# A change to a kernel

A Trainium2 kernel in Tile for eight cores. Each change is traced through the code before it is run; then its result is given, and at the end why.

## The inputs

From the reference program:

~~~python
kernel_name = 'mk_prb_d1_jaxref_r8_01c802'
~~~

The reference program's inputs, by name, type and shape, before any split over the cores:

~~~text
L0_attn_x: bfloat16 [32, 256, 128]
L0_attn_wq: bfloat16 [128, 1024]
L0_attn_wk: bfloat16 [128, 256]
L0_attn_wv: bfloat16 [128, 256]
L0_attn_wr: bfloat16 [128, 64]
L0_attn_wo: bfloat16 [1024, 128]
L0_ffn_Win: bfloat16 [128, 64]
L0_ffn_bin_: bfloat16 [64]
L0_ffn_W1: bfloat16 [64, 16]
L0_ffn_b1: bfloat16 [64, 16]
L0_ffn_W2: bfloat16 [64, 16]
L0_ffn_b2: bfloat16 [64]
L0_ffn_Wout: bfloat16 [64, 128]
L0_ffn_bout: bfloat16 [128]
~~~

## The kernel

This version passes the check below. Lines that stand in the diff are not repeated here, as marked.

~~~python
# ... lines 1 to 3 stand in the diff
import concourse.tile as tile
from concourse import mybir
BF = mybir.dt.bfloat16
F32 = mybir.dt.float32
ACT = mybir.ActivationFunctionType
ALU = mybir.AluOpType
AX = mybir.AxisListType
NB = 4
# ... lines 12 to 143 stand in the diff
            L = pp.tile([128, 128, 4], F32, name="L")
            DVE.tensor_copy(L[:].rearrange("p a n -> p (a n)"), lp[:].rearrange("p a n -> p (a n)"))
            g0 = pp.tile([128, 128, 3], F32, name="g0")
            g1 = pp.tile([128, 128, 2], F32, name="g1")
            g2 = pp.tile([128, 128, 1], F32, name="g2")
            DVE.tensor_tensor(out=g0[:], in0=L[:, :, 0:1].broadcast_to([128, 128, 3]), in1=L[:, :, 1:4], op=ALU.is_ge)
            DVE.tensor_tensor(out=g1[:], in0=L[:, :, 1:2].broadcast_to([128, 128, 2]), in1=L[:, :, 2:4], op=ALU.is_ge)
            DVE.tensor_tensor(out=g2[:], in0=L[:, :, 2:3], in1=L[:, :, 3:4], op=ALU.is_ge)
            M = pp.tile([128, 128, 4], BF, name="M")
            u = pp.tile([128, 4, 128], F32, name="u")
            G01, G02, G03 = (g0[:, :, i] for i in range(3))
            G12, G13 = (g1[:, :, i] for i in range(2))
            G23 = g2[:, :, 0]
            stt = DVE.scalar_tensor_tensor
            stt(out=u[:, 0], in0=G01, scalar=-2.0, in1=G02, op0=ALU.add, op1=ALU.add)
            stt(out=M[:, :, 0], in0=G03, scalar=-1.0, in1=u[:, 0], op0=ALU.mult, op1=ALU.is_le)
            stt(out=u[:, 1], in0=G12, scalar=-1.0, in1=G13, op0=ALU.add, op1=ALU.add)
            DVE.tensor_tensor(out=M[:, :, 1], in0=G01, in1=u[:, 1], op=ALU.is_le)
            DVE.tensor_tensor(out=u[:, 2], in0=G02, in1=G12, op=ALU.add)
            DVE.tensor_tensor(out=M[:, :, 2], in0=G23, in1=u[:, 2], op=ALU.is_ge)
            stt(out=u[:, 3], in0=G03, scalar=-1.0, in1=G13, op0=ALU.add, op1=ALU.add)
            stt(out=M[:, :, 3], in0=G23, scalar=-1.0, in1=u[:, 3], op0=ALU.mult, op1=ALU.is_ge)
            po = pq.tile([128, NBLK, 64], F32, tag="rt", name="po", bufs=2)
            PE.matmul(po[:].rearrange("p a n -> p (a n)"), upper, M[:].rearrange("p a n -> p (a n)"), start=True, stop=False, skip_group_check=True)
            Mv = M[:].rearrange("p (b t h) n -> p b t (h n)", b=NB, t=2)
            pov = po[:].rearrange("p (b t) n -> p b t n", t=2)
            PE.matmul(pov[:, :, 1, :], onesm, Mv[:, :, 0, :], start=False, stop=True, skip_group_check=True)
            m4 = M[:].rearrange("p (k h) n -> p k h n", k=NBLK)
            m0, m1, m2, m3 = (m4[:, :, :, i] for i in range(4))
            OA = TM[:, :, 0]
            OB = TM[:, :, 1]
            DVE.tensor_copy(OA[:, :, :, 0], m0)
            DVE.tensor_tensor(out=OA[:, :, :, 1], in0=m1, in1=m0, op=ALU.is_gt)
            DVE.tensor_tensor(out=OA[:, :, :, 2], in0=m2, in1=m3, op=ALU.mult)
# ... lines 178 to 222 stand in the diff
                DVE.tensor_scalar(
# ... lines 224 to 250 stand in the diff
                for jb in range(4):
# ... lines 252 to 302 stand in the diff
        with contextlib.ExitStack() as ms:
            rp_ = ms.enter_context(tc.sbuf_pool(name="rope", bufs=2))
            kp = ms.enter_context(tc.sbuf_pool(name="qkr", bufs=2))
            ppool = ms.enter_context(tc.sbuf_pool(name="pp", bufs=12))
            yp = ms.enter_context(tc.sbuf_pool(name="yn", bufs=2))
            hp = ms.enter_context(tc.sbuf_pool(name="ffh", bufs=2))
            op_ = ms.enter_context(tc.sbuf_pool(name="outp", bufs=2))
# ... lines 310 to 346 stand in the diff
            yTss = {}
# ... lines 348 to 378 stand in the diff
            def tri_mul(j, k):
                pt = PT[j, k]
# ... lines 381 to 389 stand in the diff
                P = [PT[j, k] for k in range(5)]
                Y = yq.tile([128, 2, 512], F32, name="Y")
                Ys[j, hh] = Y
                big, small = [], []
                for s in range(2):
                    for t in range(2):
                        p0, p1, p2 = P[t], P[2 + t], P[4]
                        big += [(0, s, p0, s * 256, 0), (1, s, p0, s * 256 + 128, 0), (1, s, p1, s * 192 + 64, 1),
                                (1, s, p2, t * 256 + s * 128, 2)]
                        small += [(0, s, p1, s * 192, 1), (1, s, p1, 384 + s * 64, 3)]
                allm = [(x, 128) for x in big] + [(x, 64) for x in small]
                for n, ((ib, s, pt, c0, jb), wd) in enumerate(allm):
                    for g in range(2):
                        rows = slice(64 * g, 64 * g + 64)
                        yc = (ib * 2 + s) * 65
                        PE.matmul(
                            Y[128 - wd : 128, g, yc : yc + 65], pt[rows, hh, c0 : c0 + wd], V[rows, b, jb, m, :],
                            start=(n == 0), stop=(n == len(allm) - 1), skip_group_check=True,
                            tile_position=(64 * g, 128 - wd),
                        )
            def norm(j, hh):
                b, m, rp = steps[j]
                h = 2 * rp + hh
                Yv = Ys[j, hh][:, :, 0:260].rearrange("p g (a c) -> p g a c", c=65)
                rl = yp.tile([128, 2, 2, 2], F32, name="rl")
                DVE.reciprocal(rl[:].rearrange("p g a s -> p g (a s)"), Yv[:, :, :, 64])
                wv_ = W[:, 2 * b : 2 * b + 2, :, 8 * m + h : 8 * m + h + 5 : 4].rearrange("p a s g -> p g a s")
                DVE.tensor_tensor(out=rl[:], in0=rl[:], in1=wv_, op=ALU.mult)
                YN = yp.tile([128, 4, 2, 64], BF, name="YN")
                DVE.tensor_tensor(
                    out=YN[:].rearrange("p a g d -> p g a d"), in0=Yv[:, :, :, 0:64],
                    in1=rl[:].rearrange("p g a s -> p g (a s)").unsqueeze(3).broadcast_to([128, 2, 4, 64]), op=ALU.mult,
                )
                YNs[j, hh] = YN
            def T(j, hh):
                b, m, rp = steps[j]
                h = 2 * rp + hh
                YN = YNs[j, hh]
                if m == 0 and rp == 0 and hh == 0:
                    yTss[b] = yp.tile([128, 8, 256], BF, name="yTs")
                yT = mq.tile([128, 256], F32, name="yT", tag="m")
                for ib in range(2):
                    for s in range(2):
                        PE.matmul(
                            yT[:, ib * 128 : ib * 128 + 128], YN[:, ib * 2 + s].rearrange("p g d -> p (g d)"), ident,
                            start=(ib == 0 and s == 0), stop=(ib == 1 and s == 1), skip_group_check=True,
                        )
                SC.copy(yTss[b][:, m * 4 + h, :], yT[:])
            def ffn(b, c2):
                if c2 == 0:
                    Hs[b] = hp.tile([128, 8, 256], BF, name="H")
                H = Hs[b]
                hq = mq.tile([128, 2, 256], F32, name="hq", tag="m")
                for c in range(2):
                    cc = c2 * 2 + c
                    PE.matmul(hq[:, c], wex[:, cc * 128 : cc * 128 + 128], xnT[:, b * 256 : b * 256 + 256], start=(c == 0), stop=(c == 1), skip_group_check=True)
                for c in range(2):
                    cc = c2 * 2 + c
                    DVE.tensor_scalar(out=H[:, cc, :], in0=hq[:, c], scalar1=fb[:, cc : cc + 1], scalar2=0.0, op0=ALU.add, op1=ALU.max)
            def finish(b):
                H, yTs = Hs[b], yTss[b]
                o = mq.tile([128, 2, 128], F32, name="o", tag="m")
                n = 0
                for c in range(16):
                    for ib in range(2):
                        lw = (H[:, c] if c < 8 else yTs[:, c - 8])[:, ib * 128 : ib * 128 + 128]
                        rw = wo2[:, c, :] if c < 8 else wo[:, c - 8, :]
                        PE.matmul(o[:, ib], lw, rw, start=(n == 0), stop=(n == 31), skip_group_check=True)
                        n += 1
                ob = op_.tile([128, 256], BF, name="ob", tag="ob", bufs=4)
                DVE.tensor_tensor(
                    out=ob[:].rearrange("p (a e) -> p a e", a=2), in0=o[:], in1=xb[:, 2 * b : 2 * b + 2, :], op=ALU.add
                )
                ev = op_.tile([128, 8, 256], BF, name="ev", tag="ev", bufs=2)
                with tc.collective(replica_groups=[list(range(8))], shared_outs=[ev[:]], sems=1) as cc:
                    (recv,) = cc.sems
                    cc.remote_dma_broadcast_einops(ev[:], ob[:], remote_sem=recv, repeat="R p f -> S p R f")
                    cc.wait_inc(recv, 16, acquire=[ev[:]])
                ov = out.rearrange("(r b) (t p) e -> b t p r e", b=NB, p=128)
                for t in range(2):
                    nc.sync.dma_start(out=ov[b, t], in_=ev[:, :, t * 128 : t * 128 + 128])
# ... lines 471 to 485 stand in the diff
                    if k == 0 and j > 0:
                        tri_mul(j - 1, 4)
                    if j < NS and k > 0:
                        tri_mul(j, k - 1)
                    if mul:
                        mul.pop(0)()
                    if k == 0 and j > 1:
                        T(j - 2, 1)
                        if (j - 2) % 4 == 3:
                            finish((j - 2) // 4)
                    if j > 0:
                        if k == 1:
                            PV(j - 1, 0)
                            norm(j - 1, 0)
                        if k == 2:
                            T(j - 1, 0)
                        if k == 3:
                            PV(j - 1, 1)
                            norm(j - 1, 1)
                    if k == 4 and j < NS:
                        ffn(j // 4, j % 4)
            T(NS - 1, 1)
            finish(NB - 1)
~~~

## The check

Each version is built for the chip and then run in the instruction-level simulator with its race detector on. The run must end, and the outputs must be finite and agree with the reference within bounds. A version can fail by a data race, a semaphore race, a deadlock, NaN or inf, wrong values, a read of memory that it has not written, or a refusal by the build. The simulator fills memory that was never written with NaN and refuses most reads of bytes that still belong to an earlier tile. Tile gives a tile its slot at its first write; tiles of one tag take their slots in the order in which the code first writes them, while other ready work may be reordered; a deadlock over slots is found when the kernel is built. The race detector takes semaphore waits and drains, with what follows from them, as order. Queue order serves between TensorE's matmuls and transposes, except in the row-tile case below; on another engine it does not order a compute instruction's write after an earlier compute instruction's read, whatever the distance. It also counts as data races, when nothing orders them, two engines on one PSUM bank and 32-partition quadrant, reads included; two matmuls from different row tiles of one tiling mode into one bank and quadrant; and two Pool instructions in which different Q7 cores both read or both write the same 16 partitions, the cores being counted from each operand's start partition. A wait on an engine's compute instruction covers its earlier compute instructions. Most reads of SBUF or PSUM bytes last written under another tensor's name are refused, padding included.

## Change 1, to the kernel above

~~~diff
--- before.py
+++ after.py
@@ -1,3 +1,4 @@
+import contextlib
 import numpy as np
 import ml_dtypes
 import concourse.bass as bass
@@ -12,132 +13,153 @@
 NBLK = 8
 BIG = 1.0e30
 MAGIC = 12582912.0
+KN = 69
+KC = 128 - KN
 def input_shard_spec():
     return {"L0_attn_x": (("core_a", "core_b", "hbm"), None, None)}
 def _bf(a):
     return np.asarray(a, dtype=np.float32).astype(ml_dtypes.bfloat16)
+NMAT = 17
 def _consts():
     ident = np.eye(128, dtype=np.float32)
     k = np.arange(128)
     upper = (k[:, None] < k[None, :]).astype(np.float32)
     ones = np.ones((128, 128), np.float32)
-    tri = ((k % 64)[:, None] <= np.arange(64)[None, :]).astype(np.float32)
     theta = (1.0 / 10000.0 ** (np.arange(0, 64, 2, dtype=np.float32) / np.float32(64))) / (2 * np.pi)
     theta = theta.astype(np.float32)
     hi = _bf(theta).astype(np.float32)
     mid = _bf(theta - hi).astype(np.float32)
     lo = _bf(theta - hi - mid).astype(np.float32)
-    angs = np.zeros((128, 128), np.float32)
-    angc = np.zeros((128, 128), np.float32)
-    for h in range(4):
-        c = slice(h * 32, h * 32 + 32)
-        for r, v in ((4, hi), (5, mid), (6, lo)):
-            angs[h * 32 + r, c] = v
-            angc[h * 32 + r, c] = v
-        angc[h * 32 + 7, c] = 0.25
-    mats = np.concatenate([ident, -ident, upper, ones, angs, angc, tri], axis=1)
+    ang = np.zeros((2, 4, 128, 128), np.float32)
+    wrap = np.zeros((2, 2, 128, 128), np.float32)
+    for h in range(16):
+        for tb in range(2):
+            for r, v in ((5, hi), (6, mid), (7, lo)):
+                ang[tb, h // 4, h * 8 + r, (h % 4) * 32 : (h % 4) * 32 + 32] = v
+                wrap[tb, h // 8, h * 8 + r, (h % 8) * 16 : (h % 8) * 16 + 16] = v[:16]
+            if tb == 1:
+                ang[tb, h // 4, h * 8 : h * 8 + 4, (h % 4) * 32 : (h % 4) * 32 + 32] = 0.25
+                wrap[tb, h // 8, h * 8 : h * 8 + 4, (h % 8) * 16 : (h % 8) * 16 + 16] = 0.25
+    nsel = np.zeros((2, 128, 128), np.float32)
+    for h in range(8):
+        for f in range(16):
+            nsel[h // 4, h * 16 + f, (h % 4) * 32 + f] = -1.0
+    tri4 = ((k % 64)[:, None] <= np.arange(KC, KC + 4)[None, :]).astype(np.float32)
+    mats = np.concatenate(
+        [ident, upper, ones] + [nsel[g] for g in range(2)] + [ang[t, q] for t in range(2) for q in range(4)]
+        + [wrap[t, m] for t in range(2) for m in range(2)] + [tri4], axis=1)
     km = np.zeros((128, 2), np.float32)
-    for h in range(4):
-        km[h * 32 : h * 32 + 4, 0] = BIG
-        km[h * 32 : h * 32 + 4, 1] = -BIG
-        km[h * 32 + 8 : h * 32 + 11, 1] = 1.0
-    return _bf(mats), km
+    for h in range(16):
+        km[h * 8 : h * 8 + 4, 0] = BIG
+        km[h * 8 : h * 8 + 4, 1] = -BIG
+        km[h * 8 + 4, 1] = 1.0
+    i = np.arange(512) % 64
+    r = np.arange(KC)
+    causal = np.concatenate(
+        [(i[None, :] == r[:, None]).astype(np.float32), -BIG * (i[None, :] > r[:, None])], axis=1)
+    return _bf(mats), km, _bf(causal)
 def kernel(tc, ins, outs):
     nc = tc.nc
     PE, DVE, POOL, SC = nc.tensor, nc.vector, nc.gpsimd, nc.scalar
     out = outs[0]
     x_d = ins["L0_attn_x"]
-    mats_np, km_np = _consts()
+    mats_np, km_np, causal_np = _consts()
     mats_d = nc.inline_tensor(mats_np, name="mats_c")
     km_d = nc.inline_tensor(km_np, name="km_c")
-    import contextlib
+    causal_d = nc.inline_tensor(causal_np, name="causal_c")
     with contextlib.ExitStack() as es:
         cp = es.enter_context(tc.sbuf_pool(name="cst", bufs=1))
-        mats = cp.tile([128, 6 * 128 + 64], BF, name="mats")
+        dp = es.enter_context(tc.tile_pool(name="dr", bufs=1, space=bass.MemoryType.DRAM))
+        mats = cp.tile([128, NMAT * 128 + 4], BF, name="mats")
         kmc = cp.tile([128, 2], F32, name="kmc")
         x_sb = cp.tile([128, NBLK, 128], BF, name="x_sb")
-        wq = cp.tile([128, 1024], BF, name="wq")
-        wk = cp.tile([128, 256], BF, name="wk")
         wv = cp.tile([128, 256], BF, name="wv")
-        wr = cp.tile([128, 64], BF, name="wr")
         wo = cp.tile([128, 8, 128], BF, name="wo")
         wex = cp.tile([128, 1024], BF, name="wex")
         wo2 = cp.tile([128, 8, 128], BF, name="wo2")
         fb = cp.tile([128, 8], F32, name="fb")
         xb = cp.tile([128, NBLK, 128], F32, name="xb")
         xnT = cp.tile([128, 1024], BF, name="xnT")
-        X1 = cp.tile([128, 4, NB, 2, 256], BF, name="X1")
-        X2 = cp.tile([128, 4, NB, 2, 256], BF, name="X2")
+        X1 = cp.tile([128, 4, 2, 1024], BF, name="X1")
+        X2 = cp.tile([128, 4, 2, 1024], BF, name="X2")
         CT = cp.tile([128, 16, 512], BF, name="CT")
         ST = cp.tile([128, 16, 512], BF, name="ST")
-        QM = cp.tile([128, 16, 512], BF, name="QM")
-        KM = cp.tile([128, 16, 512], BF, name="KM")
+        CQK = cp.tile([128, NB, 2, 512], BF, name="CQK")
+        QK = [cp.tile([128, 8, 1024], BF, name=f"QK{i}") for i in range(2)]
         V = cp.tile([128, NB, 4, 2, 65], BF, name="V")
         W = cp.tile([128, NBLK, 2, 16], F32, name="W")
-        nc.sync.dma_start(out=x_sb[:], in_=x_d.rearrange("b (t p) e -> p (b t) e", p=128))
-        nc.scalar.dma_start(out=mats[:], in_=mats_d[:, :])
+        kd = dp.tile([2, 128, 1024], BF, name="kd")
+        cd = [dp.tile([128, 1024], BF, name=f"cd{b}") for b in range(NB)]
+        ps = contextlib.ExitStack()
+        pp = ps.enter_context(tc.sbuf_pool(name="pro", bufs=1))
+        pp2 = ps.enter_context(tc.sbuf_pool(name="pro2", bufs=2))
+        pq = ps.enter_context(tc.psum_pool(name="prq", bufs=1))
+        wq = pp.tile([128, 1024], BF, name="wq")
+        wk = pp.tile([128, 256], BF, name="wk")
+        wr = pp.tile([128, 64], BF, name="wr")
+        xv = x_d.rearrange("b (t p) e -> p (b t) e", p=128)
+        nc.sync.dma_start(out=x_sb[:], in_=xv)
+        nc.scalar.dma_start(out=mats[:, 0:384], in_=mats_d[:, 0:384])
         nc.sync.dma_start(out=wr[:], in_=ins["L0_attn_wr"][:, :])
-        nc.scalar.dma_start(out=kmc[:], in_=km_d[:, :])
+        nc.sync.dma_start(out=wk[:], in_=ins["L0_attn_wk"][:, :])
         nc.sync.dma_start(out=wq[:], in_=ins["L0_attn_wq"][:, :])
-        nc.scalar.dma_start(out=wk[:], in_=ins["L0_attn_wk"][:, :])
-        nc.scalar.dma_start(out=wv[:], in_=ins["L0_attn_wv"][:, :])
-        wo_v = ins["L0_attn_wo"].rearrange("(m p h d) e -> p d m h e", m=2, p=2, h=4)
-        wqr = cp.tile([128, 4, 2, 4, 32], BF, name="wqr")
-        wkr = cp.tile([128, 4, 2, 4, 32], BF, name="wkr")
-        for p in range(2):
-            for m in range(2):
-                nc.sync.dma_start(
-                    out=wo[64 * p : 64 * p + 64, 4 * m : 4 * m + 4, :], in_=wo_v[p][:, m]
-                )
-        ident = mats[:, 0:128]
-        nident = mats[:, 128:256]
-        upper = mats[:, 256:384]
-        onesm = mats[:, 384:512]
-        angs = mats[:, 512:640]
-        angc = mats[:, 640:768]
-        tri = mats[:, 768:832]
+        nc.sync.dma_start(out=wv[:], in_=ins["L0_attn_wv"][:, :])
+        nc.sync.dma_start(out=mats[:, 384:], in_=mats_d[:, 384:])
+        nc.sync.dma_start(out=kmc[:], in_=km_d[:, :])
+        K1 = pp.tile([128, 2, 1024], BF, name="K1")
+        wqr = pp.tile([128, 4, 2, 128], BF, name="wqr")
+        wkr = pp.tile([128, 2, 128], BF, name="wkr")
+        def mat(i):
+            return mats[:, i * 128 : i * 128 + 128]
+        ident, upper, onesm = mat(0), mat(1), mat(2)
+        nsel = [mat(3 + g) for g in range(2)]
+        ang = [[mat(5 + 4 * t + q) for q in range(4)] for t in range(2)]
+        wrap = [[mat(13 + 2 * t + m) for m in range(2)] for t in range(2)]
+        tri4 = mats[:, NMAT * 128 : NMAT * 128 + 4]
         def unit_cols(k):
             if k < 2:
                 return [(k, 0, 0, 256, 0)]
             if k < 4:
                 return [(k - 2, 1, 0, 192, 64), (k - 2, 3, 384, 64, 192)]
             return [(0, 2, 0, 128, 128), (1, 2, 256, 128, 128)]
-        with contextlib.ExitStack() as ps:
-            pp = ps.enter_context(tc.sbuf_pool(name="pro", bufs=1))
-            pp2 = ps.enter_context(tc.sbuf_pool(name="pro2", bufs=2))
-            pq = ps.enter_context(tc.psum_pool(name="prq", bufs=1))
-            TM = pp.tile([128, NBLK, 2, 16, 32], BF, name="TM")
+        with ps:
+            TM = pp.tile([128, NBLK, 2, 16, 8], BF, name="TM")
+            POOL.tensor_copy(wkr[:].rearrange("p f (g d) -> p g f d", g=4), wk[:].rearrange("p (g f d) -> p g f d", g=4, f=2))
+            for q in range(4):
+                POOL.tensor_copy(
+                    wqr[:, q].rearrange("p f (h d) -> p f h d", h=4),
+                    wq[:].rearrange("p (g h f d) -> p g f h d", g=4, h=4, f=2)[:, q],
+                )
             POOL.memset(TM[:].rearrange("p a b c d -> p (a b c d)"), 0.0)
             xnl = pp.tile([128, 1024], BF, name="xnl")
             st = pp.tile([128, NBLK, 6], F32, name="st")
             mv = pp.tile([128, NBLK, 2], F32, name="mv")
+            rs = pp.tile([128, NBLK], F32, name="rs")
+            nb_ = pp.tile([128, NBLK], F32, name="nb_")
             for t in range(NBLK):
                 DVE.bn_stats(st[:, t, :], x_sb[:, t, :])
+            for t in range(NBLK):
                 DVE.bn_aggr(mv[:, t, :], st[:, t, :])
-            ve = pp.tile([128, NBLK], F32, name="ve")
-            rs = pp.tile([128, NBLK], F32, name="rs")
-            DVE.tensor_scalar(out=ve[:], in0=mv[:, :, 1], scalar1=1e-5, scalar2=None, op0=ALU.add)
-            DVE.reciprocal(ve[:], ve[:])
-            SC.activation(rs[:], ve[:], ACT.Sqrt)
+            POOL.tensor_scalar(out=rs[:], in0=mv[:, :, 1], scalar1=1e-5, scalar2=-0.5, op0=ALU.add, op1=ALU.pow)
+            DVE.scalar_tensor_tensor(out=nb_[:], in0=mv[:, :, 0], scalar=-1.0, in1=rs[:], op0=ALU.mult, op1=ALU.mult)
             xnf = pp.tile([128, NBLK, 128], F32, name="xnf")
             xhi = pp.tile([128, NBLK, 128], BF, name="xhi")
             xlo = pp.tile([128, NBLK, 128], BF, name="xlo")
             for t in range(NBLK):
+                SC.activation(xhi[:, t, :], x_sb[:, t, :], ACT.Identity, scale=rs[:, t : t + 1], bias=nb_[:, t : t + 1])
                 DVE.tensor_scalar(
                     out=xnf[:, t, :], in0=x_sb[:, t, :], scalar1=mv[:, t, 0:1], scalar2=rs[:, t : t + 1],
                     op0=ALU.subtract, op1=ALU.mult,
                 )
+            lp = pq.tile([128, NBLK, 64], F32, tag="rt", name="lp", bufs=2)
             for hf in range(2):
                 s = slice(4 * hf, 4 * hf + 4)
-                SC.copy(xhi[:, s, :], xnf[:, s, :])
                 DVE.tensor_sub(xlo[:, s, :], xnf[:, s, :], xhi[:, s, :])
-            for src, dst in ((xhi, xnT), (xlo, xnl)):
-                for hf in range(2):
+                for src, dst in ((xhi, xnT), (xlo, xnl)):
                     tp = pq.tile([128, 512], BF, tag="tp", name="tp", bufs=2)
                     for t in range(4):
                         PE.transpose(tp[:, t * 128 : t * 128 + 128], src[:, 4 * hf + t, :], ident)
                     SC.copy(dst[:, hf * 512 : hf * 512 + 512], tp[:])
-            lp = pq.tile([128, NBLK, 64], F32, tag="rt", name="lp", bufs=2)
             for t in range(NBLK):
                 PE.matmul(lp[:, t, :], xnT[:, t * 128 : t * 128 + 128], wr[:], start=(t == 0), stop=False, skip_group_check=True)
                 PE.matmul(lp[:, t, :], xnl[:, t * 128 : t * 128 + 128], wr[:], start=False, stop=(t == NBLK - 1), skip_group_check=True)
@@ -178,45 +200,76 @@
             DVE.tensor_tensor(out=OB[:, :, :, 1], in0=m0, in1=m1, op=ALU.mult)
             DVE.tensor_tensor(out=OB[:, :, :, 2], in0=m2, in1=m3, op=ALU.is_gt)
             DVE.tensor_copy(OB[:, :, :, 3], m3)
-            POOL.memset(TM[:, :, :, :, 7], 1.0)
             pos4 = po[:].rearrange("p k (h n) -> p k h n", n=4)
             for s in range(2):
                 pr = pp2.tile([128, NBLK, 16, 4], F32, tag="pr", name="pr")
                 DVE.tensor_tensor(out=pr[:], in0=pos4, in1=TM[:, :, s, :, 0:4], op=ALU.mult)
                 psl = pp2.tile([128, NBLK, 16], F32, tag="psl", name="psl")
                 DVE.tensor_reduce(out=psl[:], in_=pr[:], axis=AX.X, op=ALU.add)
-                DVE.tensor_copy(
-                    TM[:, :, s, :, 4:7], psl[:].unsqueeze(3).broadcast_to([128, NBLK, 16, 3])
+                DVE.tensor_scalar(
+                    out=TM[:, :, s, :, 5:8], in0=psl[:].unsqueeze(3).broadcast_to([128, NBLK, 16, 3]),
+                    scalar1=-128.0, scalar2=None, op0=ALU.add,
                 )
             L4 = L[:].rearrange("p (k h) n -> p k h n", k=NBLK)
+            df = pp.tile([128, NBLK, 16, 4], F32, name="df")
+            d2 = pp.tile([128, NBLK, 16, 2], F32, name="d2")
             dd = pp.tile([128, NBLK, 16], F32, name="dd")
-            df = pp.tile([128, NBLK, 16, 4], F32, name="df")
             POOL.tensor_tensor(out=df[:], in0=TM[:, :, 0, :, 0:4], in1=TM[:, :, 1, :, 0:4], op=ALU.subtract)
             POOL.tensor_tensor(out=df[:], in0=df[:], in1=L4, op=ALU.mult)
-            DVE.tensor_reduce(out=dd[:], in_=df[:], axis=AX.X, op=ALU.add)
+            POOL.tensor_tensor(out=d2[:], in0=df[:, :, :, 0:2], in1=df[:, :, :, 2:4], op=ALU.add)
+            POOL.tensor_tensor(out=dd[:], in0=d2[:, :, :, 0], in1=d2[:, :, :, 1], op=ALU.add)
+            for f in range(2):
+                for c in range(2):
+                    pj = pq.tile([128, 512], F32, tag="pj", name="pj", bufs=2)
+                    PE.matmul(pj[:], wkr[:, f], xnT[:, c * 512 : c * 512 + 512], start=True, stop=True)
+                    SC.copy(K1[:, f, c * 512 : c * 512 + 512], pj[:])
+                nc.sync.dma_start(out=kd[f], in_=K1[:, f, :])
+            for q in range(4):
+                for f, X in ((0, X1), (1, X2)):
+                    nc.sync.dma_start(
+                        out=X[:, q, 1, :],
+                        in_=kd[f, 32 * q : 32 * q + 32, :].unsqueeze(0).broadcast_to([4, 32, 1024]),
+                    )
+            for q in range(4):
+                for f, X in ((0, X1), (1, X2)):
+                    for c in range(2):
+                        pj = pq.tile([128, 512], F32, tag="pj", name="pj", bufs=2)
+                        PE.matmul(pj[:], wqr[:, q, f], xnT[:, c * 512 : c * 512 + 512], start=True, stop=True)
+                        SC.copy(X[:, q, 0, c * 512 : c * 512 + 512], pj[:])
+            def slot_rows(b):
+                tq = pq.tile([128, 512], BF, tag="tp", name="tq", bufs=2)
+                for s in range(2):
+                    for t in range(2):
+                        PE.transpose(
+                            tq[:, s * 256 + t * 128 : s * 256 + t * 128 + 128],
+                            TM[:, 2 * b + t, s].rearrange("p h r -> p (h r)"), ident,
+                        )
+                SC.copy(CQK[:, b, 0], tq[:])
+                DVE.tensor_scalar(
+                    out=CQK[:, b, 1], in0=CQK[:, b, 0], scalar1=kmc[:, 0:1], scalar2=kmc[:, 1:2],
+                    op0=ALU.mult, op1=ALU.add,
+                )
+                nc.sync.dma_start(out=cd[b][:], in_=CQK[:, b].rearrange("p a x -> p (a x)"))
+            def tables(b, m):
+                for tb, dst in ((0, ST), (1, CT)):
+                    wp = pq.tile([128, 512], F32, tag="rt", name="wp", bufs=2)
+                    PE.matmul(wp[:], wrap[tb][m], CQK[:, b, 0], start=True, stop=True)
+                    nn = pp2.tile([128, 512], BF, tag="nn", name="nn", bufs=3)
+                    DVE.tensor_scalar(out=nn[:], in0=wp[:], scalar1=MAGIC, scalar2=-MAGIC, op0=ALU.add, op1=ALU.add)
+                    for g in range(2):
+                        q = 2 * m + g
+                        ap_ = pq.tile([128, 512], F32, tag="ang", name="ang", bufs=2)
+                        PE.matmul(ap_[:], ang[tb][q], CQK[:, b, 0], start=True, stop=False)
+                        PE.matmul(ap_[:], nsel[g], nn[:], start=False, stop=True)
+                        SC.activation(dst[:, b * 4 + q, :], ap_[:], ACT.Sin, scale=6.2831845)
             for b in range(NB):
-                for q in range(4):
-                    bq = b * 4 + q
-                    tq = pq.tile([128, 512], BF, tag="tp", name="tq", bufs=2)
-                    for s in range(2):
-                        for t in range(2):
-                            PE.transpose(
-                                tq[:, s * 256 + t * 128 : s * 256 + t * 128 + 128],
-                                TM[:, 2 * b + t, s, 4 * q : 4 * q + 4, :].rearrange("p h r -> p (h r)"),
-                                ident,
-                            )
-                    SC.copy(QM[:, bq, :], tq[:])
-                    for an, dst in ((angs, ST), (angc, CT)):
-                        ap_ = pq.tile([128, 512], F32, tag="ang", name="ang", bufs=2)
-                        PE.matmul(ap_[:], an, QM[:, bq, :], start=True, stop=True)
-                        nn = pp2.tile([128, 512], BF, tag="nn", name="nn")
-                        DVE.tensor_scalar(out=nn[:], in0=ap_[:], scalar1=MAGIC, scalar2=-MAGIC, op0=ALU.add, op1=ALU.add)
-                        PE.matmul(ap_[:], nident, nn[:], start=False, stop=True, skip_group_check=True)
-                        SC.activation(dst[:, bq, :], ap_[:], ACT.Sin, scale=6.2831845)
-                    DVE.tensor_scalar(
-                        out=KM[:, bq, :], in0=QM[:, bq, :], scalar1=kmc[:, 0:1], scalar2=kmc[:, 1:2],
-                        op0=ALU.mult, op1=ALU.add,
-                    )
+                slot_rows(b)
+                for m in range(2):
+                    tables(b, m)
+            for i in range(2):
+                nc.sync.dma_start(
+                    out=QK[i][KN:128], in_=causal_d[:, :].unsqueeze(1).broadcast_to([KC, 8, 1024])
+                )
             th = pp.tile([128, NBLK, 16], F32, name="th")
             SC.activation(th[:], dd[:], ACT.Tanh, scale=0.5)
             for s in range(2):
@@ -224,27 +277,8 @@
                     out=W[:, :, s, :], in0=th[:], scalar1=(0.5 if s == 0 else -0.5), scalar2=0.5,
                     op0=ALU.mult, op1=ALU.add,
                 )
-            wq_v = wq[:].rearrange("p (g h f d) -> p g f h d", g=4, h=4, f=2)
-            wk_v = wk[:].rearrange("p (g f d) -> p g f d", g=4, f=2)
-            for q in range(4):
-                POOL.tensor_copy(wqr[:, q], wq_v[:, q])
-                POOL.tensor_copy(wkr[:, q], wk_v[:, q].unsqueeze(2).broadcast_to([128, 2, 4, 32]))
-            wvr = pp.tile([128, 2, 2, 64], BF, name="wvr")
-            POOL.tensor_copy(wvr[:], wv[:].rearrange("p (m g d) -> p g m d", m=2, g=2))
-            wv_v = wv[:].rearrange("p (m g d) -> p g m d", m=2, g=2)
-            for q in range(4):
-                for f, X in ((0, X1), (1, X2)):
-                    for kq in range(2):
-                        for c in range(2):
-                            pj = pq.tile([128, 512], F32, tag="pj", name="pj", bufs=2)
-                            lw = (wqr if kq == 0 else wkr)[:, q, f].rearrange("p h d -> p (h d)")
-                            PE.matmul(pj[:], lw, xnT[:, c * 512 : c * 512 + 512], start=True, stop=True)
-                            dst = X[:, q, 2 * c : 2 * c + 2, kq, :]
-                            src = pj[:].rearrange("p (b i) -> p b i", b=2)
-                            if c == 0:
-                                DVE.tensor_copy(dst, src)
-                            else:
-                                SC.copy(dst, src)
+            wvr = pp.tile([128, 2, 128], BF, name="wvr")
+            POOL.tensor_copy(wvr[:].rearrange("p g (m d) -> p g m d", m=2), wv[:].rearrange("p (m g d) -> p g m d", m=2, g=2))
             POOL.memset(V[:, :, :, :, 64], 1.0)
             for b in range(NB):
                 vp = pq.tile([128, 4, 2, 64], F32, tag="pj", name="vp", bufs=2)
@@ -252,51 +286,59 @@
                     for g in range(2):
                         tk = b * 256 + jb * 64
                         PE.matmul(
-                            vp[64 * g : 64 * g + 64, jb], xnT[:, tk : tk + 64], wvr[:, g].rearrange("p m d -> p (m d)"),
+                            vp[64 * g : 64 * g + 64, jb], xnT[:, tk : tk + 64], wvr[:, g],
                             start=(jb == 0), stop=(jb == 3), skip_group_check=True,
                         )
                 SC.copy(V[:, b, :, :, 0:64], vp[:])
             win = pp.tile([128, 64], BF, name="win")
-            w1b = pp.tile([128, 64, 16], BF, name="w1b")
+            sm = pp.tile([64, 3, 16], BF, name="sm")
+            sb = pp.tile([64, 2], BF, name="sb")
+            wou = pp.tile([64, 128], BF, name="wou")
+            bo = pp.tile([1, 128], BF, name="bo")
             nc.sync.dma_start(out=win[:], in_=ins["L0_ffn_Win"][:, :])
-            nc.sync.dma_start(
-                out=w1b[:].rearrange("p m h -> p (m h)"),
-                in_=ins["L0_ffn_W1"].rearrange("m h -> (m h)").unsqueeze(0).broadcast_to([128, 1024]),
-            )
-            POOL.tensor_tensor(
-                out=wex[:].rearrange("p (m h) -> p m h", m=64), in0=w1b[:],
-                in1=win[:].unsqueeze(2).broadcast_to([128, 64, 16]), op=ALU.mult,
-            )
-            wor = pp.tile([128, 8, 128], BF, name="wor")
-            wout_d = ins["L0_ffn_Wout"]
+            for i, nm in enumerate(("W1", "W2", "b1")):
+                nc.sync.dma_start(out=sm[:, i], in_=ins["L0_ffn_" + nm][:, :])
+            nc.sync.dma_start(out=sb[:, 0:1], in_=ins["L0_ffn_bin_"][:].unsqueeze(1))
+            nc.sync.dma_start(out=sb[:, 1:2], in_=ins["L0_ffn_b2"][:].unsqueeze(1))
+            nc.sync.dma_start(out=wou[:], in_=ins["L0_ffn_Wout"][:, :])
+            nc.sync.dma_start(out=bo[:], in_=ins["L0_ffn_bout"][:].unsqueeze(0))
+            wo_v = ins["L0_attn_wo"].rearrange("(m p h d) e -> p d m h e", m=2, p=2, h=4)
+            for p in range(2):
+                for m in range(2):
+                    nc.sync.dma_start(out=wo[64 * p : 64 * p + 64, 4 * m : 4 * m + 4, :], in_=wo_v[p][:, m])
+            D = pp.tile([64, 3, 64, 16], BF, name="D")
+            for i in range(3):
+                POOL.tensor_tensor(
+                    out=D[:, i], in0=ident[0:64, 0:64].unsqueeze(2).broadcast_to([64, 64, 16]),
+                    in1=sm[:, i].unsqueeze(1).broadcast_to([64, 64, 16]), op=ALU.mult,
+                )
+            wt = pq.tile([64, 128], BF, tag="tp", name="wt", bufs=2)
+            PE.transpose(wt[:], win[:], ident)
+            winT = pp.tile([64, 128], BF, name="winT")
+            SC.copy(winT[:], wt[:])
+            Df = [D[:, i].rearrange("p m h -> p (m h)") for i in range(3)]
+            for c in range(2):
+                we = pq.tile([128, 512], F32, tag="pj", name="we", bufs=2)
+                PE.matmul(we[:], winT[:], Df[0][:, c * 512 : c * 512 + 512], start=True, stop=True)
+                SC.copy(wex[:, c * 512 : c * 512 + 512], we[:])
+            for c4 in range(2):
+                w2p = pq.tile([128, 4, 128], F32, tag="pj", name="w2p", bufs=2)
+                for c in range(4):
+                    cc = c4 * 4 + c
+                    PE.matmul(w2p[:, c], Df[1][:, cc * 128 : cc * 128 + 128], wou[:], start=(c == 0), stop=(c == 3), skip_group_check=True)
+                SC.copy(wo2[:, c4 * 4 : c4 * 4 + 4], w2p[:])
+            fbp = pq.tile([128, 8], F32, tag="rt", name="fbp", bufs=2)
             for c in range(8):
-                nc.sync.dma_start(
-                    out=wor[:, c, :],
-                    in_=wout_d[c * 8 : c * 8 + 8, :].unsqueeze(1).broadcast_to([8, 16, 128]),
-                )
-            sm = pp.tile([128, 4, 8], BF, name="sm")
-            nc.scalar.dma_start(out=sm[:, 0, :], in_=ins["L0_ffn_W1"].rearrange("(c m) h -> (m h) c", c=8))
-            nc.scalar.dma_start(out=sm[:, 1, :], in_=ins["L0_ffn_b1"].rearrange("(c m) h -> (m h) c", c=8))
-            nc.scalar.dma_start(out=sm[:, 2, :], in_=ins["L0_ffn_W2"].rearrange("(c m) h -> (m h) c", c=8))
-            bin_v = ins["L0_ffn_bin_"].rearrange("(c m) -> c m", c=8)
-            for c in range(8):
-                nc.scalar.dma_start(out=sm[:, 3, c : c + 1], in_=bin_v[c].unsqueeze(1).broadcast_to([8, 16]).unsqueeze(2))
-            smf = pp.tile([128, 4, 8], F32, name="smf")
-            DVE.tensor_copy(smf[:], sm[:])
-            DVE.tensor_mul(fb[:], smf[:, 0, :], smf[:, 3, :])
-            DVE.tensor_add(fb[:], fb[:], smf[:, 1, :])
-            for c in range(8):
-                DVE.tensor_scalar(out=wo2[:, c, :], in0=wor[:, c, :], scalar1=smf[:, 2, c : c + 1], scalar2=None, op0=ALU.mult)
-            b2t = pp.tile([64, 1], BF, name="b2t")
-            wou = pp.tile([64, 128], BF, name="wou")
-            bo = pp.tile([128, 128], BF, name="bo")
-            nc.scalar.dma_start(out=b2t[:], in_=ins["L0_ffn_b2"][:].unsqueeze(1))
-            nc.scalar.dma_start(out=wou[:], in_=wout_d[:, :])
-            nc.scalar.dma_start(out=bo[:], in_=ins["L0_ffn_bout"][:].unsqueeze(0).broadcast_to([128, 128]))
+                PE.matmul(fbp[:, c : c + 1], Df[0][:, c * 128 : c * 128 + 128], sb[:, 0:1], start=(c == 0), stop=False, skip_group_check=True)
+                PE.matmul(fbp[:, c : c + 1], Df[2][:, c * 128 : c * 128 + 128], onesm[0:64, 0:1], start=False, stop=(c == 7), skip_group_check=True)
+            DVE.tensor_copy(fb[:], fbp[:])
             bp = pq.tile([128, 128], F32, tag="rt", name="bp", bufs=2)
-            PE.matmul(bp[:], b2t[:].broadcast_to([64, 128]), wou[:], start=True, stop=True)
+            b2b = pp.tile([64, 128], BF, name="b2b")
+            POOL.tensor_copy(b2b[:], sb[:, 1:2].broadcast_to([64, 128]))
+            PE.matmul(bp[:], b2b[:], wou[:], start=True, stop=False)
+            PE.matmul(bp[:], onesm[0:1, :], bo[:], start=False, stop=True)
             bsum = pp.tile([128, 128], F32, name="bsum")
-            DVE.tensor_add(bsum[:], bp[:], bo[:])
+            SC.copy(bsum[:], bp[:])
             POOL.tensor_tensor(
                 out=xb[:], in0=x_sb[:], in1=bsum[:].unsqueeze(1).broadcast_to([128, NBLK, 128]), op=ALU.add
             )
@@ -310,37 +352,45 @@
             sq = ms.enter_context(tc.psum_pool(name="psc", bufs=2))
             yq = ms.enter_context(tc.psum_pool(name="psy", bufs=1))
             mq = ms.enter_context(tc.psum_pool(name="psm", bufs=2))
-            def rope(b, q):
+            def mask_rows(o):
+                b, m = o // 2, o % 2
+                nc.sync.dma_start(
+                    out=QK[o % 2][64:KN], in_=cd[b][:].rearrange("(m h r) x -> m r h x", m=2, r=8)[m, 0:5]
+                )
+            def rope(b, q, add):
                 bq = b * 4 + q
+                dst = QK[(b * 2 + q // 2) % 2]
                 sh = [128, 2, 2, 256]
-                x1 = X1[:, q, b].unsqueeze(2).broadcast_to(sh)
-                x2 = X2[:, q, b].unsqueeze(2).broadcast_to(sh)
+                sl = slice(b * 256, b * 256 + 256)
+                x1 = X1[:, q, :, sl].unsqueeze(2).broadcast_to(sh)
+                x2 = X2[:, q, :, sl].unsqueeze(2).broadcast_to(sh)
                 c_ = CT[:, bq].rearrange("p (s i) -> p s i", s=2).unsqueeze(1).broadcast_to(sh)
                 s_ = ST[:, bq].rearrange("p (s i) -> p s i", s=2).unsqueeze(1).broadcast_to(sh)
                 prod = []
-                R = ropes.setdefault((b, q // 2), {})
                 def mul(nm, a, t):
                     o = rp_.tile(sh, BF, name=nm, tag="prod", bufs=6)
                     DVE.tensor_tensor(out=o[:], in0=a, in1=t, op=ALU.mult)
                     prod.append(o)
-                def one():
-                    mul("x1c", x1, c_)
+                def summed(half):
+                    r = kp.tile(sh, BF, name=f"r{half}", tag=f"r{half}")
+                    add.tensor_tensor(
+                        out=r[:], in0=prod[2 * half][:], in1=prod[2 * half + 1][:],
+                        op=ALU.add if half else ALU.subtract,
+                    )
+                    for h in range(4):
+                        nc.sync.dma_start(
+                            out=dst[32 * half : 32 * half + 32, (q % 2) * 4 + h, :],
+                            in_=r[32 * h : 32 * h + 32].rearrange("p a s i -> p (a s i)"),
+                        )
                 def two():
                     mul("x2s", x2, s_)
-                    r1 = kp.tile(sh, BF, name="r1", tag=f"r1_{q % 2}")
-                    POOL.tensor_tensor(out=r1[:], in0=prod[0][:], in1=prod[1][:], op=ALU.subtract)
-                    R[q % 2] = [r1]
-                def three():
-                    mul("x2c", x2, c_)
+                    summed(0)
                 def four():
                     mul("x1s", x1, s_)
-                    r2 = kp.tile(sh, BF, name="r2", tag=f"r2_{q % 2}")
-                    POOL.tensor_tensor(out=r2[:], in0=prod[2][:], in1=prod[3][:], op=ALU.add)
-                    R[q % 2].append(r2)
-                return [one, two, three, four]
+                    summed(1)
+                return [lambda: mul("x1c", x1, c_), two, lambda: mul("x2c", x2, c_), four]
             steps = [(b, m, rp) for b in range(NB) for m in range(2) for rp in range(2)]
             NS = len(steps)
-            ropes = {}
             PT = {}
             YNs = {}
             Ys = {}
@@ -348,31 +398,24 @@
             Hs = {}
             def S(j, k):
                 b, m, rp = steps[j]
-                R = ropes[b, m]
+                qk = QK[(j // 2) % 2]
                 su = sq.tile([128, 2, 512], F32, name="su")
-                segs = unit_cols(k)
-                nmm = 3 * len(segs)
-                n = 0
-                for ps_ in range(3):
-                    for t, jb, c0, w, i0 in segs:
-                        for hh in range(2):
-                            for g in range(2):
-                                h = rp * 2 + hh
-                                bq = b * 4 + 2 * m + g
-                                rows = slice(32 * h, 32 * h + 32)
-                                if ps_ < 2:
-                                    r = R[g][ps_]
-                                    lw = r[rows, 1, t, jb * 64 : jb * 64 + 64]
-                                    rh = r[rows, 0, :, i0:256]
-                                else:
-                                    lw = KM[rows, bq, t * 256 + jb * 64 : t * 256 + jb * 64 + 64]
-                                    rh = QM[rows, bq, :].rearrange("p (s i) -> p s i", s=2)[:, :, i0:256]
-                                PE.matmul(
-                                    su[64 * g : 64 * g + 64, hh, c0 : c0 + 2 * w], lw, rh,
-                                    start=(n == 0), stop=(n == nmm - 1), skip_group_check=True,
-                                    tile_position=(32 * h, 64 * g),
-                                )
-                        n += 1
+                mms = []
+                for t, jb, c0, w, i0 in unit_cols(k):
+                    mms.append((128, t, jb, c0, w, i0, 0, 64))
+                    if w > 64:
+                        mms.append((KN, t, jb, c0, w, i0, 64, w))
+                for n, (kk, t, jb, c0, w, i0, a, z) in enumerate(mms):
+                    for hh in range(2):
+                        for g in range(2):
+                            hd = g * 4 + rp * 2 + hh
+                            lw = qk[0:kk, hd, 512 + t * 256 + jb * 64 : 512 + t * 256 + jb * 64 + 64]
+                            rh = qk[0:kk, hd, 0:512].rearrange("p (s i) -> p s i", s=2)[:, :, i0 + a : i0 + z]
+                            o = su[64 * g : 64 * g + 64, hh, c0 : c0 + 2 * w].rearrange("p (s i) -> p s i", s=2)[:, :, a:z]
+                            PE.matmul(
+                                o, lw, rh, start=(n == 0), stop=(n == len(mms) - 1), skip_group_check=True,
+                                tile_position=(0, 64 * g),
+                            )
                 pt = ppool.tile([128, 2, 512], BF, name="pt")
                 SC.activation(pt[:], su[:], ACT.Exp, scale=0.125)
                 PT[j, k] = pt
@@ -381,9 +424,9 @@
                 segs = unit_cols(k)
                 for t, jb, c0, w, i0 in segs[: 1 if k == 4 else 2]:
                     ns = 4 if k == 4 else 2
-                    v = pt[:, :, c0 : c0 + ns * w].rearrange("p a (s i) -> p a s i", s=ns)[:, :, :, 0:64]
+                    v = pt[:, :, c0 : c0 + ns * w].rearrange("p a (s i) -> p a s i", s=ns)[:, :, :, KC : KC + 4]
                     DVE.tensor_tensor(
-                        out=v, in0=v, in1=tri.unsqueeze(1).unsqueeze(1).broadcast_to([128, 2, ns, 64]), op=ALU.mult
+                        out=v, in0=v, in1=tri4.unsqueeze(1).unsqueeze(1).broadcast_to([128, 2, ns, 4]), op=ALU.mult
                     )
             def PV(j, hh):
                 b, m, rp = steps[j]
@@ -471,15 +514,17 @@
             man = ms.enter_context(
                 tc.manual_schedule(engines={mybir.EngineType.PE, mybir.EngineType.Activation, mybir.EngineType.DVE})
             )
+            mask_rows(0)
             for q in range(2):
-                for f in rope(0, q):
+                for f in rope(0, q, DVE):
                     f()
             for j in range(NS + 1):
                 mul = []
-                if j + 2 < NS + 1:
-                    o = j // 2 + 1
-                    if o < NS // 2:
-                        mul = rope(o // 2, 2 * (o % 2) + j % 2)
+                o = j // 2 + 1
+                if o < NS // 2:
+                    if j % 2 == 0:
+                        mask_rows(o)
+                    mul = rope(o // 2, 2 * (o % 2) + j % 2, POOL)
                 for k in range(5):
                     if j < NS:
                         S(j, k)
~~~

### Trace

1. Hunks in order.
   - Constants: `KN = 69`, `KC = 59`, 17 matrices plus `tri4`, and a `causal` table of [59, 1024].
   - Tiles: wq/wk/wr move to `pro`. New are CQK, QK[0..1], and the DRAM tiles kd and cd[b]. X1/X2 become [128,4,2,1024]; QM and KM go.
   - Prologue: `pow` on POOL, xhi from an ACTIVATE, and TM with 8 rows per head, position in rows 5:8.
   - Tables: K is projected once and replicated through DRAM. The rounding uses `wrap`, then `nsel`.
   - FFN weights and the bias `fb` come from matmuls with D.
   - Main loop: rope output goes by DMA into QK, `mask_rows` is new, S is one contraction of 128 or 69 rows, and `tri_mul` covers 4 columns.

2. Matrix indices. 3 + 2 + 8 + 4 = 17 = NMAT. nsel is at 3,4; ang `5 + 4*t + q` gives 5..12; wrap `13 + 2*t + m` gives 13..16; tri4 is at columns 2176:2180. The two DMAs cover 0:384 and 384 onward, so every column is written.

3. Is the angle still right? TM rows per head are 0:4 one-hot, 4 zero from the memset, and 5:8 position − 128. Positions 0..255 become −128..127, exact in bf16. The shift is common to q and k, so the rotated product is unchanged. The 0.25 now comes from the four one-hot rows, which sum to 1.
   Only frequencies 0..15 are rounded. Does frequency 16 stay in range? 0.01/2π·128 = 0.204, plus 0.25 = 0.454 < 0.5, so yes. `wrap` column (h%8)*16+f matches the row h*16+f of `nsel`, which sends −1 to (h%4)*32+f for g = h//4, and q = 2m+g. The index chain agrees.

4. The K path. `kd[f]` row 32g+d comes from wkr order (g d). Then `kd[f, 32*q : 32*q + 32, :].unsqueeze(0).broadcast_to([4, 32, 1024])` goes to [128,1024]. Is the shape mismatch refused? The passing version copied [8,16,128] into `wor[:, c, :]`, which is [128,128], so the builder accepts such a split. Row h*32+d receives kv group q, as the old broadcast weight gave. DRAM tiles are Tile tiles, so write then read is tracked.

5. QK rows. Rope writes `dst[32 * half : 32 * half + 32, (q % 2) * 4 + h, :]`, giving rows 0:64 for heads 0..7. `mask_rows` writes 64:69 from `"(m h r) x -> m r h x"` [m, 0:5], shape [5,8,1024]. The causal DMA writes 69:128, shape [59,8,1024], in both buffers. All 128 rows have a writer, and later rope rounds never overwrite the causal rows.
   The head index hd = g*4 + rp*2 + hh matches h = rp*2+hh in q = 2m+g. The q half is 0:512 and the k half 512:1024, matching `p (a s i)`.

6. Mask values. K rows 0:4 are BIG·onehot − BIG, so equal experts give 0 and others −1e30. Row 4 is 0·1. The causal row r gives 1·(−BIG) when i%64 = r and key > r, for r = 0..58. Queries 59..62 remain, and tri4 compares k%64 with 59..62; query 63 sees all. The largest magnitude is about 2e30, finite in fp32, so exp gives 0.

7. S columns. k=0: (t 0, jb 0, c0 0, w 256) gives a 128-row matmul on 0:64 and a 69-row one on 64:256, for both s. k=2: w 192, i0 64, then w 64 at c0 384, three entries. k=4: two segments of w 128, four entries. The union is all 512 columns in each case.
   `start=(n == 0)` is issued once per hh (bank) and g (two quadrants). Later entries write disjoint columns with clear bits, so they overwrite, as the Trainium skill's PSUM page describes. Tile positions (0, 64g) share one row tile, so no row-tile conflict arises.

8. QK reuse. At j=0, o=1 fills QK[1] while S(0) reads QK[0]. At j=2, o=2 fills QK[0], last read by S(1,4), traced earlier. At j=14, o=8 is not < 8, so nothing is written. Tile holds the write behind those reads.
   Could slots lock? The first two ropes use 8 prods over 6 slots, but DVE adds free them in order. Later, POOL adds wait on r slots, which wait on DMAs, which wait only on earlier S. No loop closes.

9. Space, in bytes. cst is about 130,928. Prologue pools are about 44,700 + 8,192. Main pools: 12,288 + 8,192 + 24,576 + about 10,300 (yn) + 8,192 + 10,240 = about 73,800. The peak is near 204,700 of about 212,800, so about 8 KiB remain, enough for padding of small tiles. PSUM prologue: tp, rt, pj, ang at 2 each = 8 banks. Main: 4 + 2 + 2 = 8.

10. Pool work. `POOL.tensor_scalar(... op1=ALU.pow)` reads SBUF fp32 only; the Trainium skill does not list pow for this engine, so some doubt stays. All Pool operands start at partition 0, so the cores match. No Pool operand lies in PSUM: dd, d2 and D are all SBUF.

11. FFN. D[m', m, h] = δ·W. wex = win·W1, wo2 = W2·Wout, fb = W1·bin + b1 through `onesm[0:64, 0:1]`. In fbp the start at c=0 clears the bits, later columns overwrite and then add. bp adds a K=1 matmul with `bo`; both matmuls sit at row position 0 and queue order serves. The bias sum is the same as before.

12. Prologue slots. rt is first written lp, po, wp..., fbp, bp; pj K, Q, vp, we, w2p; tp tp, tq, wt. Each reader depends only on earlier tiles: wp needs TM, TM needs po, po needs lp. No cross-tag circle is seen. xlo = xnf − xhi absorbs the rounding of the ACTIVATE form.

13. Weighing. No fault was found. The riskiest new access is the 128-row read of QK mixing three writers; it closes with `out=QK[i][KN:128]` together with the mask and rope DMAs under the same tile. Residual doubt lies in pow on Pool and in DMA shapes. The forecast is a pass.

Verdict before the run: it passes the check (chance of passing: 79 in 100).

### Result

The version was refused by the build.

~~~text
AssertionError: tensor_scalar on nc.gpsimd: op0=add and op1=pow must each be one of bypass, add, subtract, mult, max, min, is_equal, is_gt, is_ge, is_le, is_lt, the Pool engine's TENSOR_SCALAR op set (neuron-cc: NCC_IXCG966 "Instruction engine check failed (Pool)"; a bit-vector op pair is a Vector-engine-only form there, NCC_IBIR766). not_equal and the bit-vector ops run on nc.vector.tensor_scalar; divide, pow, mod and abs_max on neither engine's tensor_scalar
~~~

## Trying a fix

The build refuses `POOL.tensor_scalar(out=rs[:], in0=mv[:, :, 1], scalar1=1e-5, scalar2=-0.5, op0=ALU.add, op1=ALU.pow)`. The message lists what nc.gpsimd takes in a tensor_scalar; op0=add is in the list and op1=pow is not. It adds that pow runs on neither engine's tensor_scalar, so moving the line to DVE would not help. Change 1 set this off by replacing the earlier add, reciprocal and Sqrt with this one line; step 10 left its doubt about pow open. A repair has to put 1/sqrt(var + 1e-5) into `rs` before `nb_`, `xhi` and `xnf` read it, with operations that exist. The add and reciprocal on DVE and the Sqrt ACTIVATE did this in the passing version. No other printed line uses pow, and the other printed Pool arithmetic uses add, subtract and mult only.

~~~diff
--- before.py
+++ after.py
@@ -141,5 +141,8 @@
             for t in range(NBLK):
                 DVE.bn_aggr(mv[:, t, :], st[:, t, :])
-            POOL.tensor_scalar(out=rs[:], in0=mv[:, :, 1], scalar1=1e-5, scalar2=-0.5, op0=ALU.add, op1=ALU.pow)
+            ve = pp.tile([128, NBLK], F32, name="ve")
+            DVE.tensor_scalar(out=ve[:], in0=mv[:, :, 1], scalar1=1e-5, scalar2=None, op0=ALU.add)
+            DVE.reciprocal(ve[:], ve[:])
+            SC.activation(rs[:], ve[:], ACT.Sqrt)
             DVE.scalar_tensor_tensor(out=nb_[:], in0=mv[:, :, 0], scalar=-1.0, in1=rs[:], op0=ALU.mult, op1=ALU.mult)
             xnf = pp.tile([128, NBLK, 128], F32, name="xnf")
~~~

The three operations are those of the passing version and leave the same value in `rs`, so the refusal goes. Tile orders the Sqrt before the readers of `rs`. The tile `ve` adds 32 bytes a partition before padding, against about 8 KiB that step 9 leaves. The build stopped early, so later lines are untried: the broadcast DMAs through `kd`, the loads into `QK`, and slots under the manual schedule. Those weigh more than the patch itself. Chance of passing: 77 in 100.

The patched version passed the check.

The run confirms that with the Pool line gone the version builds and agrees with the reference; it was not run on a chip. The rest of change 1, which the refusal had left untried, passed with it, the `kd` broadcasts, the `QK` loads and the manual schedule included. The patch cures the fault. It gives up the single Pool instruction for `rs`, and with it a ScalarE that needs no `Sqrt` there.

## Why change 1 failed

The op pair alone decides: both ops of a Pool `tensor_scalar` must be in that engine's set, whatever the shapes, memories, order or data. The build states this rule. Before the change, `ve` and `rs` were made by an add and a reciprocal on `DVE` and a `Sqrt` on `SC`, so no power op was asked of any engine. That route agrees with the Trainium skill's page on ScalarE, which recommends a VectorE reciprocal followed by a `Sqrt` ACTIVATE.

On a chip. The build refuses this version, so no program exists and nothing reaches a chip.

The trace in hindsight. Step 10 reached the line, quoted its `op1=ALU.pow`, and let it go with "some doubt stays", having checked only memory, dtype and start partition. Whether the op itself is legal on Pool was assumed. The diff pointed at it: the removed lines computed the same value through `reciprocal` and `ACT.Sqrt`, and the other Pool arithmetic in the printed code uses add, subtract or mult, so `pow` had no precedent there. Step 13 named the doubt and still ranked the QK read as the riskiest access; the patched version passed with that read unchanged.

The entry counts of step 7 were recounted. For k=4, `unit_cols` gives two segments of w 128, each adding a 128-row and a 69-row entry, which is four; for k=2 it is three; and k=0 is a single segment with two entries. Those counts hold. The runs showed no second fault.

To carry over. When a change puts arithmetic on Pool through `tensor_scalar`, check each of `op0` and `op1` against the ops that engine takes; an op that stands nowhere else in the kernel and replaces a working two-engine route deserves more than a noted doubt.
